# A change to a kernel

A Trainium2 kernel in Tile for eight cores. Each change is traced through the code before it is run; then its result is given, and at the end why.

## The inputs

From the reference program:

~~~python
kernel_name = 'mk_seq_preln_d1_jaxref_r8_6539bb'
~~~

The reference program's inputs, by name, type and shape, before any split over the cores:

~~~text
L0_attn_hidden_states: bfloat16 [8, 512, 128]
L0_attn_norm_w: bfloat16 [128]
L0_attn_in_proj_w: bfloat16 [128, 5152]
L0_attn_conv_w: bfloat16 [3072, 4]
L0_attn_conv_b: bfloat16 [3072]
L0_attn_dt_bias: bfloat16 [32]
L0_attn_A_log: bfloat16 [32]
L0_attn_D: bfloat16 [32]
L0_attn_gate_norm_w: bfloat16 [2048]
L0_attn_out_proj_w: bfloat16 [2048, 128]
L0_ffn_ln1_g: bfloat16 [128]
L0_ffn_ln1_b: bfloat16 [128]
L0_ffn_w1: bfloat16 [512, 128]
L0_ffn_b1: bfloat16 [512]
L0_ffn_ln2_g: bfloat16 [512]
L0_ffn_ln2_b: bfloat16 [512]
L0_ffn_w2: bfloat16 [128, 512]
L0_ffn_b2: bfloat16 [128]
~~~

## The kernel

This version passes the check below. Parts that the changes do not touch are left out, as marked.

~~~python
import numpy as np
import ml_dtypes
import concourse.bass as bass
import concourse.tile as tile
from concourse import mybir
F32 = mybir.dt.float32
BF16 = mybir.dt.bfloat16
ACT = mybir.ActivationFunctionType
OP = mybir.AluOpType
AX = mybir.AxisListType
EPS = 1e-5
NCH = 4
# ... lines 13 to 15 left out
CLAMP = -80.0
LNMIN = 2.0 ** -63
def input_shard_spec():
    return {"L0_attn_hidden_states": (("core_a", "core_b", "hbm"), None, None)}
def _consts():
# ... lines 21 to 28 left out
    for h in range(32):
        for q in range(3):
            rd[(h % 16) * 3 + q, h, :] = 1.0
    rd[48:112] = ((t[None, None, :] // 2) == np.arange(64)[:, None, None])
    ident = np.eye(128, dtype=np.float32)
    causal = (t[:, None] <= t[None, :]).astype(np.float32)
    misc = np.concatenate([ident, causal, np.ones((128, 128), np.float32)], axis=1)
    return ld.reshape(76, 1024).astype(bf), rd.reshape(112, 4096).astype(bf), misc.astype(bf)
def bcast(ap, axis, n):
    a = ap.unsqueeze(axis)
    s = list(a.shape)
    s[axis] = n
    return a.to_broadcast(s)
def kernel(tc, ins, outs):
    nc = tc.nc
    V, S, G, T, SY = nc.vector, nc.scalar, nc.gpsimd, nc.tensor, nc.sync
    out = outs[0]
    c_ld, c_rd, c_misc = _consts()
    d_ld = nc.inline_tensor(c_ld, name="c_ld")
    d_rd = nc.inline_tensor(c_rd, name="c_rd")
    d_misc = nc.inline_tensor(c_misc, name="c_misc")
    P = "L0_attn_"
    Fp = "L0_ffn_"
    x_d = ins[P + "hidden_states"]
    win = ins[P + "in_proj_w"]
    with tc.sbuf_pool(name="w", bufs=1) as wp, tc.sbuf_pool(name="k", bufs=2) as kp, \
# ... lines 55 to 61 stand in the diff
        def psD(shape, dt=F32, name="bankD"):
            return pD.tile(shape, dt, tag="bankD", name=name)
        def psM(shape, dt=F32, name="bankM"):
            return pM.tile(shape, dt, tag="bankM", name=name)
        mhalf = wp.tile([128, 8], F32, name="mhalf")
        V.memset(mhalf[:], -0.5)
        econ = wp.tile([128, 1], F32, name="econ")
        V.memset(econ[:], float(np.e))
        warm = wp.tile([128, 1], F32, name="warm")
        V.memset(warm[:], 1.0)
        def rsqrt(ap):
            G.tensor_tensor(out=ap, in0=ap, in1=mhalf[:, 0:ap.shape[1]], op=OP.pow)
        def table(func):
            S.activation(out=warm[:], in_=warm[:], func=func)
        def after(a, b):
            tc.add_manual_dep(a.ins, b.ins.name, mybir.DependencyInfo(mybir.DependencyClass.NoSync,
                              mybir.DependencyReason.DATA), reason="opens the bank")
        xb = wp.tile([128, NCH, 128], BF16, name="xb")
        SY.dma_start(out=xb[:], in_=x_d[0].rearrange("(c p) d -> p c d", p=128))
        t1 = ep.tile([24, 128, 4], BF16, name="t1")
        S.dma_start(out=t1[:], in_=ins[P + "conv_w"][:].rearrange("(j p) k -> j p k", p=128))
        misc = wp.tile([128, 3, 128], BF16, name="misc")
        SY.dma_start(out=misc[:], in_=d_misc[:].rearrange("p (a b) -> p a b", a=3))
        ident, causal, ones = misc[:, 0, :], misc[:, 1, :], misc[:, 2, :]
        table(ACT.Sqrt)
        nwc = wp.tile([128, 1], BF16, name="nwc")
        S.dma_start(out=nwc[:], in_=ins[P + "norm_w"][:].unsqueeze(1))
        Wbc = ep.tile([128, 1056], BF16, name="Wbc")
        SY.dma_start(out=Wbc[:], in_=win[:, 4096:5152])
        Wz = ep.tile([128, 2048], BF16, name="Wz")
        SY.dma_start(out=Wz[:], in_=win[:, 0:2048])
        pr2 = ep.tile([2, 4, 32], BF16, name="pr2")
        G.dma_start(out=pr2[0:1], in_=ins[P + "dt_bias"][:].partition_broadcast(4).unsqueeze(0))
        G.dma_start(out=pr2[1:2], in_=ins[P + "A_log"][:].partition_broadcast(4).unsqueeze(0))
        pr = ep.tile([64, 128], BF16, name="pr")
        V.memset(pr[:], 0.0)
        G.dma_start(out=pr[0:24, :], in_=ins[P + "conv_b"][:].rearrange("(j p) -> j p", p=128))
        dsm = ep.tile([64, 2], BF16, name="dsm")
        G.dma_start(out=dsm[32:48, :], in_=ins[P + "D"][:].rearrange("(a b) -> a b", b=2))
        G.dma_start(out=pr[48:64, :], in_=ins[P + "gate_norm_w"][:].rearrange("(j p) -> j p", p=128))
# ... lines 102 to 110 stand in the diff
            SY.dma_start(out=Wks[i][:].rearrange("p j k c -> p (j k c)"),
                         in_=cw_dr[i * 8:i * 8 + 8, :].rearrange("j x -> (j x)").partition_broadcast(128))
        def prep(j0, n):
# ... lines 114 to 128 stand in the diff
            V.bn_stats(out=st[:, c, :], in_=xb[:, c, :])
        for c in range(NCH):
            V.bn_aggr(out=mv[:, c, :], in_=st[:, c, :])
# ... lines 132 to 141 stand in the diff
                            op0=OP.subtract, op1=OP.mult)
        xnT = ep.tile([128, 516], BF16, name="xnT")
        V.memset(xnT[:, 0:3], 0.0)
        xtp = psA([128, NCH, 128], BF16, "xtp")
# ... lines 146 to 210 stand in the diff
        pf = wp.tile([128, 14], F32, name="pf")
        pfb = wp.tile([128, 14], BF16, name="pfb")
        b1c, l1g, l1b = pf[:, 0:4], pf[:, 12:13], pf[:, 13:14]
        def params():
            V.tensor_copy(out=pr[32:48, :].rearrange("a (b p) -> a b p", b=2), in_=bcast(dsm[32:48, :], 2, 64))
            prp = psM([128, 64], BF16, "prp")
            T.transpose(prp[:], pr[:], ident[0:64, 0:64])
            V.tensor_copy(out=pc[:], in_=prp[:])
            V.tensor_copy(out=pcb[:], in_=prp[:])
            G.tensor_tensor(out=diagD[:], in0=bcast(ident, 1, 16), in1=bcast(pcb[:, 32:48], 2, 128), op=OP.mult)
            G.tensor_tensor(out=wo[:], in0=wo[:], in1=bcast(pcb[:, 48:64], 2, 128), op=OP.mult)
        def ffn_params():
            prp = psM([128, 14], BF16, "prpf")
            T.transpose(prp[:], prf[:], ident[0:14, 0:14])
            V.tensor_copy(out=pf[:], in_=prp[:])
            V.tensor_copy(out=pfb[:], in_=prp[:])
        rsqrt(r1[:])
        diagD = wp.tile([128, 16, 128], BF16, name="diagD")
        base = wp.tile([128, NCH, 128], F32, name="base")
        for c in range(NCH):
            G.tensor_scalar(out=base[:, c, :], in0=xb[:, c, :], scalar1=mv[:, c, 0:1], scalar2=r1[:, c:c + 1],
                            op0=OP.subtract, op1=OP.mult)
        G.tensor_tensor(out=base[:], in0=base[:], in1=xb[:], op=OP.add)
# ... lines 234 to 245 stand in the diff
            S.activation(out=sz[:, j, :], in_=acc[:], func=ACT.Silu)
        Gms, E2s, decs, btoks, xtoks, xws, Hs = {}, {}, {}, {}, {}, {}, {}
        L3 = wp.tile([128, 8, 4, 128], BF16, name="L3")
        Ls = [Wks[2], Wks[0], Wks[1], L3]
        E23 = wp.tile([128, 2048], BF16, name="E23")
        E2t = {1: Wz, 2: E23, 3: Wx}
        wdec = wp.tile([128, 128], BF16, name="wdec")
        def toks(c):
            return slice(c * 128, (c + 1) * 128)
        def scores(c):
            tok = toks(c)
            Gm = wp.tile([128, 4, 2, 128], BF16, name=f"Gm{c}")
            gp = [psD([128, 4, 128], F32, "gp") for _ in range(2)]
            for g2 in range(4):
                for par in range(2):
                    r = slice(par * 64, par * 64 + 64)
                    T.matmul(gp[par][:, g2, :], lhsT=bct[r, g2, tok], rhs=bct[r, 4 + g2, tok], start=True, stop=True)
            for par in range(2):
                V.tensor_tensor(out=Gm[:, :, par, :], in0=gp[par][:], in1=bcast(causal, 1, 4), op=OP.mult)
            Gms[c] = Gm
            if c < NCH - 1:
                btok = wp.tile([128, 512], BF16, name=f"btok{c}")
                bp = psM([128, 4, 128], BF16, "bp")
                for g2 in range(4):
                    T.transpose(bp[:, g2, :], bct[:, g2, tok], ident)
                V.tensor_copy(out=btok[:], in_=bp[:].rearrange("p a b -> p (a b)"))
                btoks[c] = btok
        def xtok_(c, b):
            if b == 0:
                xtoks[c] = wp.tile([128, 2048], BF16, name=f"xtok{c}")
            tp = psM([128, 8, 128], BF16, "tpx")
            for j in range(8):
                T.transpose(tp[:, j, :], xT[:, b * 8 + j, toks(c)], ident)
            V.tensor_copy(out=xtoks[c][:, b * 1024:(b + 1) * 1024], in_=tp[:].rearrange("p a b -> p (a b)"))
        def ends():
            wps = psM([128, 128], F32, "wps")
            T.transpose(wps[:], wl[:], identf[:])
            V.tensor_copy(out=wdec[:], in_=wps[:])
        def load_e2(c):
            src = ec_dr[c * 32:c * 32 + 32, :].rearrange("(g r h) t -> r g (h t)", r=2, h=4)
            for par in range(2):
                SY.dma_start(out=E2t[c][par * 64:par * 64 + 64, :].rearrange("p (g x) -> p g x", g=4),
                             in_=src[par].partition_broadcast(64))
            E2s[c] = E2t[c][:].rearrange("p (g h t) -> p g h t", g=4, h=4)
        def ct(c):
            dec = wp.tile([128, 4, 4, 1], F32, name=f"dec{c}")
            G.tensor_copy(out=dec[:], in_=E2s[c][:, :, :, 127:128])
            decs[c] = dec
            G.tensor_tensor(out=E2s[c], in0=E2s[c], in1=bcast(bct[:, 4:8, toks(c)], 2, 4), op=OP.mult)
        def xw_(c, b):
            if b == 0:
                xws[c] = wp.tile([128, 32, 64], BF16, name=f"xw{c}")
# ... lines 298 to 309 stand in the diff
            Hn = wp.tile([128, 4, 4, 64], BF16, name=f"H{c}")
            if c > 0:
                Hd = wp.tile([128, 4, 4, 64], F32, name="Hd")
                G.tensor_tensor(out=Hd[:], in0=Hs[c - 1][:], in1=decs[c][:].to_broadcast([128, 4, 4, 64]), op=OP.mult)
            for b in range(2):
                sp = psM([128, 2, 4, 64], F32, "sp")
                for k in range(2):
                    for par in range(2):
                        g = 2 * (b * 2 + k) + par
                        T.matmul(sp[par * 64:par * 64 + 64, k].rearrange("p a b -> p (a b)"),
                                 lhsT=btoks[c][:, g * 64:(g + 1) * 64],
                                 rhs=xw[:, 4 * g:4 * g + 4, :].rearrange("p a b -> p (a b)"), start=True, stop=True)
                bs = slice(b * 2, b * 2 + 2)
                if c == 0:
                    S.copy(out=Hn[:, bs], in_=sp[:])
                else:
# ... lines 326 to 332 stand in the diff
            for i in range(2):
                for par in range(2):
                    g = 4 * q + 2 * i + par
                    for b in range(2):
                        j = 2 * g + b
                        mm = T.matmul(yps[par][:, i, b, :], lhsT=diagD[:, j, :], rhs=xT[:, j, tok],
                                      start=(i == 0 and b == 0), stop=False, skip_group_check=True)
                        if i == 0 and b == 0:
                            opener[par] = mm
                        else:
                            after(mm, opener[par])
            for i in range(2):
                for par in range(2):
                    g = 4 * q + 2 * i + par
                    for hh in range(4):
                        h = 4 * g + hh
                        o = slice((hh % 2) * 64, (hh % 2) * 64 + 64)
                        T.matmul(yps[par][o, i, hh // 2, :], lhsT=xtoks[c][:, h * 64:(h + 1) * 64], rhs=Ls[c][:, g, hh, :],
                                 start=False, stop=(c == 0), skip_group_check=True)
            if c > 0:
                for i in range(2):
                    for hh in range(4):
                        for par in range(2):
                            g2 = 2 * q + i
                            r = slice(par * 64, par * 64 + 64)
# ... lines 358 to 366 stand in the diff
                V.tensor_tensor(out=szv[:, q, :, par, :, tok], in0=src, in1=szv[:, q, :, par, :, tok], op=OP.mult)
        gsqs, rgs, x1s, hTs, ges, f1s = {}, {}, {}, {}, {}, {}
# ... lines 369 to 437 stand in the diff
        G.memset(epsc[:], EPS)
        onesf = ep.tile([128, 128], F32, name="onesf")
# ... lines 440 to 445 stand in the diff
        scs = ep.tile([128, 2], F32, name="scs")
        terns = []
        w1T = wp.tile([128, 4, 128], BF16, name="w1T")
        w2T = ep.tile([128, 4, 128], BF16, name="w2T")
        w2c = wp.tile([128, 4, 132], BF16, name="w2c")
        w2g = ep.tile([128, 4, 128], BF16, name="w2g")
        bias2 = wp.tile([128, 128], F32, name="bias2")
        def ffn_scales():
            for i, src in enumerate((w1s[:].rearrange("p j d -> p (j d)"), w2s[:])):
                V.tensor_reduce(out=asum[:, i:i + 1], in_=src, axis=AX.X, op=OP.add, apply_absolute_value=True)
        def ffn_means():
            mp = psM([128, 2], F32, "mp")
# ... lines 458 to 463 stand in the diff
                neg = ep.tile([128, 512], BF16, name=f"neg{i}")
                V.tensor_scalar(out=pos[:], in0=src, scalar1=scs[:, i:i + 1], scalar2=0.5, op0=OP.mult, op1=OP.is_gt)
                V.tensor_scalar(out=neg[:], in0=src, scalar1=scs[:, i:i + 1], scalar2=-0.5, op0=OP.mult, op1=OP.is_lt)
                V.tensor_tensor(out=pos[:], in0=pos[:], in1=neg[:], op=OP.subtract)
                terns.append(pos)
        def ffn_transpose():
            for q_, dst in zip(terns, (w1T, w2T)):
                tp = psM([128, 4, 128], BF16, "tp")
                for j in range(4):
                    T.transpose(tp[:, j, :], q_[:, j * 128:(j + 1) * 128], ident)
                V.tensor_copy(out=dst[:], in_=tp[:])
            V.tensor_tensor(out=w2g[:], in0=w2T[:], in1=bcast(pfb[:, 4:8], 2, 128), op=OP.mult)
        def ffn_center():
            cs2 = psM([128, 128], F32, "cs2")
            for j in range(4):
                T.matmul(cs2[:], lhsT=ones, rhs=w2g[:, j, :], start=(j == 0), stop=(j == 3))
            V.scalar_tensor_tensor(out=w2c[:, :, 0:128], in0=bcast(cs2[:], 1, 4), scalar=-1.0 / 512.0, in1=w2g[:],
                                   op0=OP.mult, op1=OP.add)
            G.memset(w2c[:, :, 128:129], 1.0)
            bps = psM([1, 128], F32, "bps")
            for j in range(4):
                T.matmul(bps[:], lhsT=pfb[:, 8 + j:9 + j], rhs=w2T[:, j, :], start=(j == 0), stop=(j == 3))
            brow = ep.tile([1, 128], F32, name="brow")
            V.scalar_tensor_tensor(out=brow[:], in0=bps[:], scalar=m2[0:1, :], in1=b2row[:], op0=OP.mult, op1=OP.add)
            return brow
        def ffn_bias(brow):
# ... lines 490 to 608 stand in the diff
~~~

## The check

Each version is built for the chip and then run in the instruction-level simulator with its race detector on. The run must end, and the outputs must be finite and agree with the reference within bounds. A version can fail by a data race, a semaphore race, a deadlock, NaN or inf, wrong values, a read of memory that it has not written, or a refusal by the build. The simulator fills memory that was never written with NaN and refuses most reads of bytes that still belong to an earlier tile. Tile gives a tile its slot at its first write; tiles of one tag take their slots in the order in which the code first writes them, while other ready work may be reordered; a deadlock over slots is found when the kernel is built.

## Change 1, to the kernel above

~~~diff
--- before.py
+++ after.py
@@ -55,7 +55,7 @@
             tc.psum_pool(name="psA", bufs=4) as pA, tc.psum_pool(name="psD", bufs=2) as pD, \
             tc.psum_pool(name="psM", bufs=2) as pM, \
             tc.tile_pool(name="dr", bufs=1, space=bass.MemoryType.DRAM) as dp, \
-            tc.manual_schedule(engines={mybir.EngineType.Activation, mybir.EngineType.PE}):
+            tc.manual_schedule(engines={mybir.EngineType.Activation, mybir.EngineType.PE, mybir.EngineType.DVE}):
         ep = wp
         def psA(shape, dt=F32, name="bankA"):
             return pA.tile(shape, dt, tag="bankA", name=name)
@@ -102,9 +102,7 @@
         rst = ep.tile([128, 128], BF16, name="rst")
         V.memset(rst[:], 1.0)
         t1k = ep.tile([24, 4, 128], BF16, name="t1k")
-        V.tensor_copy(out=t1k[:], in_=t1[:].rearrange("j p k -> j k p"))
         cw_dr = dp.tile([24, 512], BF16, name="cw_dr")
-        SY.dma_start(out=cw_dr[:], in_=t1k[:].rearrange("j k p -> j (k p)"))
         Wks = [ep.tile([128, 8, 4, 128], BF16, name=f"Wk{i}") for i in range(3)]
         Wx = ep.tile([128, 2048], BF16, name="Wx")
         def load_cw(i):
@@ -114,15 +112,9 @@
             wsrc = Wbc[:, (j0 - 16) * 128:(j0 - 16 + n) * 128] if j0 >= 16 else Wx[:, j0 * 128:(j0 + n) * 128]
             wk = Wks[j0 // 8][:, j0 % 8:j0 % 8 + n]
             V.tensor_tensor(out=wk, in0=wk, in1=bcast(wsrc.rearrange("p (j c) -> p j c", j=n), 2, 4), op=OP.mult)
-        load_cw(2)
         SY.dma_start(out=Wx[:], in_=win[:, 2048:4096])
-        load_cw(0)
-        load_cw(1)
         RD = wp.tile([124, 4096], BF16, name="RD")
         LD = wp.tile([124, 2, 512], BF16, name="LD")
-        SY.dma_start(out=RD[0:48, :], in_=d_rd[0:48, :])
-        SY.dma_start(out=RD[60:124, :], in_=d_rd[48:112, :])
-        SY.dma_start(out=LD[48:124, :, :], in_=d_ld[:].rearrange("p (a b) -> p a b", a=2))
         st = wp.tile([128, NCH, 6], F32, name="st")
         mv = wp.tile([128, NCH, 2], F32, name="mv")
         for c in range(NCH):
@@ -132,10 +124,16 @@
         r2 = wp.tile([128, NCH], F32, name="r2")
         V.tensor_scalar(out=r2[:], in0=mv[:, :, 1], scalar1=1.0 + EPS, scalar2=EPS * EPS, op0=OP.mult, op1=OP.add)
         S.activation(out=r2[:], in_=r2[:], func=ACT.Sqrt)
-        table(ACT.Softplus)
+        table(ACT.Silu)
+        V.tensor_copy(out=t1k[:], in_=t1[:].rearrange("j p k -> j k p"))
         V.reciprocal(out=r2[:], in_=r2[:])
-        r1 = wp.tile([128, NCH], F32, name="r1")
-        V.tensor_scalar(out=r1[:], in0=mv[:, :, 1], scalar1=EPS, scalar2=None, op0=OP.add)
+        SY.dma_start(out=cw_dr[:], in_=t1k[:].rearrange("j k p -> j (k p)"))
+        load_cw(2)
+        load_cw(0)
+        load_cw(1)
+        SY.dma_start(out=RD[0:48, :], in_=d_rd[0:48, :])
+        SY.dma_start(out=RD[60:124, :], in_=d_rd[48:112, :])
+        SY.dma_start(out=LD[48:124, :, :], in_=d_ld[:].rearrange("p (a b) -> p a b", a=2))
         xn = ep.tile([128, NCH, 128], BF16, name="xn")
         for c in range(NCH):
             V.tensor_scalar(out=xn[:, c, :], in0=xb[:, c, :], scalar1=mv[:, c, 0:1], scalar2=r2[:, c:c + 1],
@@ -146,65 +144,72 @@
         for c in range(NCH):
             T.transpose(xtp[:, c, :], xn[:, c, :], ident)
         V.tensor_scalar(out=xnT[:, 3:515], in0=xtp[:].rearrange("p c t -> p (c t)"), scalar1=nwc[:], scalar2=None, op0=OP.mult)
-        dtp = psA([128, 128], F32, "dtp")
+        dtp = psM([128, 128], F32, "dtp")
         for c in range(NCH):
             T.matmul(dtp[c * 32:c * 32 + 32, :], lhsT=Wbc[:, 1024:1056], rhs=xnT[:, 3 + 128 * c:131 + 128 * c],
                      start=True, stop=True)
         pr2p = psM([128, 2], BF16, "pr2p")
         T.transpose(pr2p[:], pr2[:].rearrange("a c h -> a (c h)"), ident[0:2, 0:2])
+        r1 = wp.tile([128, NCH], F32, name="r1")
+        V.tensor_scalar(out=r1[:], in0=mv[:, :, 1], scalar1=EPS, scalar2=None, op0=OP.add)
         dtb = ep.tile([128, 1], F32, name="dtb")
         V.tensor_copy(out=dtb[:], in_=pr2p[:, 0:1])
         aneg = ep.tile([128, 1], F32, name="aneg")
         V.tensor_scalar(out=aneg[:], in0=pr2p[:, 1:2], scalar1=88.0, scalar2=-88.0, op0=OP.min, op1=OP.max)
         G.tensor_tensor(out=aneg[:], in0=econ[:], in1=aneg[:], op=OP.pow)
-        V.tensor_scalar(out=aneg[:], in0=aneg[:], scalar1=-1.0, scalar2=None, op0=OP.mult)
         dt = ep.tile([128, 128], F32, name="dt")
-        S.activation(out=dt[:], in_=dtp[:], func=ACT.Softplus, bias=dtb[:])
-        table(ACT.Ln)
         lnd = ep.tile([128, 128], F32, name="lnd")
-        V.tensor_scalar(out=lnd[:], in0=dt[:], scalar1=LNMIN, scalar2=None, op0=OP.max)
-        S.activation(out=lnd[:], in_=lnd[:], func=ACT.Ln)
-        table(ACT.Exp)
-        V.tensor_scalar(out=dt[:], in0=dt[:], scalar1=aneg[:], scalar2=CLAMP, op0=OP.mult, op1=OP.max)
         ca = ep.tile([128, 2, 128], F32, name="ca")
-        V.tensor_tensor_scan(out=ca[:, 0, :], data0=rst[:], data1=dt[:], initial=0.0, op0=OP.mult, op1=OP.add)
-        V.tensor_tensor(out=ca[:, 1, :], in0=lnd[:], in1=ca[:, 0, :], op=OP.subtract)
         wl = ep.tile([128, 128], F32, name="wl")
-        V.tensor_scalar(out=wl[:], in0=ca[:, 1, :], scalar1=ca[:, 0, 127:128], scalar2=None, op0=OP.add)
         ec = ep.tile([128, 128], BF16, name="ec")
-        S.activation(out=ec[:], in_=ca[:, 0, :], func=ACT.Exp)
-        S.activation(out=wl[:], in_=wl[:], func=ACT.Exp)
-        table(ACT.Silu)
         ec_dr = dp.tile([128, 128], BF16, name="ec_dr")
-        SY.dma_start(out=ec_dr[:], in_=ec[:])
         pcs = ep.tile([128, 3, 2, 128], BF16, name="pcs")
-        V.tensor_copy(out=pcs[:, 0], in_=ca[:])
-        V.tensor_tensor(out=ca[:], in0=ca[:], in1=pcs[:, 0], op=OP.subtract)
-        V.tensor_copy(out=pcs[:, 1], in_=ca[:])
-        V.tensor_tensor(out=pcs[:, 2], in0=ca[:], in1=pcs[:, 1], op=OP.subtract)
         c_dr = dp.tile([128, 3, 128], BF16, name="c_dr")
         a_dr = dp.tile([128, 3, 128], BF16, name="a_dr")
-        SY.dma_start(out=c_dr[:], in_=pcs[:, :, 0, :])
-        SY.dma_start(out=a_dr[:], in_=pcs[:, :, 1, :])
-        for c in range(NCH):
-            hs = slice(c * 32, c * 32 + 32)
-            SY.dma_start(out=RD[48 + 3 * c:51 + 3 * c, :].rearrange("q (h t) -> q h t", h=32),
-                         in_=c_dr[hs].rearrange("h q t -> q h t"))
-            SY.dma_start(out=LD[0:48, :, c * 128:c * 128 + 128], in_=a_dr[hs].rearrange("(f h) q t -> (h q) f t", f=2))
+        def dt_a():
+            table(ACT.Softplus)
+            S.activation(out=dt[:], in_=dtp[:], func=ACT.Softplus, bias=dtb[:])
+            table(ACT.Ln)
+            V.tensor_scalar(out=aneg[:], in0=aneg[:], scalar1=-1.0, scalar2=None, op0=OP.mult)
+            V.tensor_scalar(out=lnd[:], in0=dt[:], scalar1=LNMIN, scalar2=None, op0=OP.max)
+            V.tensor_scalar(out=dt[:], in0=dt[:], scalar1=aneg[:], scalar2=CLAMP, op0=OP.mult, op1=OP.max)
+            V.tensor_tensor_scan(out=ca[:, 0, :], data0=rst[:], data1=dt[:], initial=0.0, op0=OP.mult, op1=OP.add)
+            S.activation(out=lnd[:], in_=lnd[:], func=ACT.Ln)
+            table(ACT.Exp)
+        def dt_b():
+            V.tensor_tensor(out=ca[:, 1, :], in0=lnd[:], in1=ca[:, 0, :], op=OP.subtract)
+            V.tensor_scalar(out=wl[:], in0=ca[:, 1, :], scalar1=ca[:, 0, 127:128], scalar2=None, op0=OP.add)
+            S.activation(out=ec[:], in_=ca[:, 0, :], func=ACT.Exp)
+            S.activation(out=wl[:], in_=wl[:], func=ACT.Exp)
+            table(ACT.Silu)
+            SY.dma_start(out=ec_dr[:], in_=ec[:])
+            V.tensor_copy(out=pcs[:, 0], in_=ca[:])
+            V.tensor_tensor(out=ca[:], in0=ca[:], in1=pcs[:, 0], op=OP.subtract)
+            V.tensor_copy(out=pcs[:, 1], in_=ca[:])
+            V.tensor_tensor(out=pcs[:, 2], in0=ca[:], in1=pcs[:, 1], op=OP.subtract)
+            SY.dma_start(out=c_dr[:], in_=pcs[:, :, 0, :])
+            SY.dma_start(out=a_dr[:], in_=pcs[:, :, 1, :])
+            for c in range(NCH):
+                hs = slice(c * 32, c * 32 + 32)
+                SY.dma_start(out=RD[48 + 3 * c:51 + 3 * c, :].rearrange("q (h t) -> q h t", h=32),
+                             in_=c_dr[hs].rearrange("h q t -> q h t"))
+                SY.dma_start(out=LD[0:48, :, c * 128:c * 128 + 128], in_=a_dr[hs].rearrange("(f h) q t -> (h q) f t", f=2))
         w1s = ep.tile([128, 4, 128], BF16, name="w1s")
         SY.dma_start(out=w1s[:], in_=ins[Fp + "w1"][:].rearrange("(j p) d -> p j d", p=128))
         w2s = ep.tile([128, 512], BF16, name="w2s")
         SY.dma_start(out=w2s[:], in_=ins[Fp + "w2"][:])
+        wo = wp.tile([128, 16, 128], BF16, name="wo")
+        SY.dma_start(out=wo[:], in_=ins[P + "out_proj_w"][:].rearrange("(j p) d -> p j d", p=128))
         prf = ep.tile([14, 128], BF16, name="prf")
         SY.dma_start(out=prf[0:4, :], in_=ins[Fp + "b1"][:].rearrange("(j p) -> j p", p=128))
         SY.dma_start(out=prf[4:8, :], in_=ins[Fp + "ln2_g"][:].rearrange("(j p) -> j p", p=128))
         SY.dma_start(out=prf[8:12, :], in_=ins[Fp + "ln2_b"][:].rearrange("(j p) -> j p", p=128))
         SY.dma_start(out=prf[12:13, :], in_=ins[Fp + "ln1_g"][:].unsqueeze(0))
         SY.dma_start(out=prf[13:14, :], in_=ins[Fp + "ln1_b"][:].unsqueeze(0))
+        b1r = ep.tile([1, 512], BF16, name="b1r")
+        SY.dma_start(out=b1r[:], in_=ins[Fp + "b1"][:].unsqueeze(0))
         b2row = wp.tile([1, 128], BF16, name="b2row")
         SY.dma_start(out=b2row[:], in_=ins[Fp + "b2"][:].unsqueeze(0))
-        wo = wp.tile([128, 16, 128], BF16, name="wo")
-        SY.dma_start(out=wo[:], in_=ins[P + "out_proj_w"][:].rearrange("(j p) d -> p j d", p=128))
         pc = wp.tile([128, 64], F32, name="pc")
         pcb = wp.tile([128, 64], BF16, name="pcb")
         conv_b = pc[:, 0:24]
@@ -234,12 +239,16 @@
         xT = wp.tile([128, 16, 512], BF16, name="xT")
         bct = wp.tile([128, 8, 512], BF16, name="bct")
         sz = wp.tile([128, 16, 512], BF16, name="sz")
-        def conv_block(j):
-            acc = psA([128, 512], F32, "conv")
+        def conv_mm(j, pool=None):
+            acc = (pool or psA)([128, 512], F32, "conv")
             for k in range(4):
                 T.matmul(acc[:], lhsT=Wks[j // 8][:, j % 8, k, :], rhs=xnT[:, k:k + 512], start=(k == 0), stop=(k == 3))
+            return acc
+        def conv_act(j, acc):
             dst = xT[:, j, :] if j < 16 else bct[:, j - 16, :]
             S.activation(out=dst, in_=acc[:], func=ACT.Silu, bias=conv_b[:, j:j + 1])
+        def conv_block(j):
+            conv_act(j, conv_mm(j))
         def z_block(j):
             acc = psA([128, 512], F32, "zp")
             T.matmul(acc[:], lhsT=Wz[:, j * 128:(j + 1) * 128], rhs=xnT[:, 3:515], start=True, stop=True)
@@ -298,12 +307,13 @@
             h = slice(b * 16, b * 16 + 16)
             G.tensor_tensor(out=xws[c][:, h], in0=xtoks[c][:, b * 1024:(b + 1) * 1024].rearrange("p (h d) -> p h d", h=16),
                             in1=bcast(wdec[:, c * 32 + b * 16:c * 32 + b * 16 + 16], 2, 64), op=OP.mult)
-        def decay(c, k):
-            L = Ls[c]
+        def decay_exp(c, k):
             for g in range(2 * k, 2 * k + 2):
                 dps = psD([128, 512], F32, "dps")
                 T.matmul(dps[:], lhsT=LD[:, g // 4, toks(c)], rhs=RD[:, g * 512:(g + 1) * 512], start=True, stop=True)
-                S.activation(out=L[:, g].rearrange("p a b -> p (a b)"), in_=dps[:], func=ACT.Exp)
+                S.activation(out=Ls[c][:, g].rearrange("p a b -> p (a b)"), in_=dps[:], func=ACT.Exp)
+        def decay_mul(c, k):
+            L = Ls[c]
             V.tensor_tensor(out=L[:, 2 * k:2 * k + 2], in0=L[:, 2 * k:2 * k + 2], in1=bcast(Gms[c][:, k], 2, 4), op=OP.mult)
         def state(c):
             xw = xws[c]
@@ -326,7 +336,8 @@
                     V.tensor_tensor(out=Hn[:, bs], in0=Hd[:, bs], in1=sp[:], op=OP.add)
             Hs[c] = Hn
         szv = sz[:].rearrange("p (q i r b) t -> p q i r b t", q=2, i=2, r=2)
-        def out_half(c, q):
+        ypss = {}
+        def out_mm(c, q):
             tok = toks(c)
             yps = [psA([128, 2, 2, 128], F32, "yps") for _ in range(2)]
             opener = [None, None]
@@ -358,9 +369,12 @@
                             o = slice((hh % 2) * 64, (hh % 2) * 64 + 64)
                             T.matmul(yps[par][o, i, hh // 2, :], lhsT=Hs[c - 1][r, g2, hh, :], rhs=E2s[c][r, g2, hh, :],
                                      start=False, stop=True, skip_group_check=True)
+            ypss[c, q] = yps
+        def out_mul(c, q):
+            tok = toks(c)
             for par in range(2):
-                src = yps[par][:]
-                if c == 2:
+                src = ypss[c, q][par][:]
+                if c == 2 or (c == 3 and par == 1):
                     yb = kp.tile([128, 2, 2, 128], BF16, tag="yb", name="yb")
                     S.copy(out=yb[:], in_=src)
                     src = yb[:]
@@ -369,69 +383,91 @@
         def square(c, hf):
             gsq = Ls[c][:, 4 * hf:4 * hf + 2].rearrange("p a b t -> p (a b) t")
             S.activation(out=gsq, in_=sz[:, 8 * hf:8 * hf + 8, toks(c)], func=ACT.Square)
+            gsqs[c, hf] = gsq
+        def sums(c, hf):
+            gsq = gsqs[c, hf]
             ssp = psM([128, 4], F32, "ssp")
             for g in range(4):
                 for b in range(2):
                     T.matmul(ssp[:, g:g + 1], lhsT=gsq[:, 2 * g + b, :], rhs=ones[:, 0:1], start=(b == 0), stop=(b == 1))
-            rg = kp.tile([128, 4], F32, tag=f"rg{hf}", name="rg")
+            rg = wp.tile([128, 4], F32, name=f"rg{c}_{hf}")
             V.tensor_scalar(out=rg[:], in0=ssp[:], scalar1=1.0 / 256.0, scalar2=EPS, op0=OP.mult, op1=OP.add)
             rsqrt(rg[:])
             rgs[c, hf] = rg
-        def project(c, hf):
-            if hf == 0:
-                x1s[c] = kp.tile([128, 128], F32, tag="x1", name="x1")
-            x1 = x1s[c]
-            op_ = psA([128, 4, 128], F32, "op")
+        ops = {}
+        def proj_mm(c, hf):
+            op_ = psD([128, 4, 128], F32, "op")
             for k in range(4):
                 for b in range(2):
                     j = 8 * hf + 2 * k + b
                     T.matmul(op_[:, k, :], lhsT=sz[:, j, toks(c)], rhs=wo[:, j, :], start=(b == 0), stop=(b == 1))
+            ops[c, hf] = op_
+        def proj_acc(c, hf):
+            if hf == 0:
+                x1s[c] = wp.tile([128, 128], F32, name=f"x1_{c}")
+            x1 = x1s[c]
             for k in range(4):
                 prev = base[:, c, :] if (hf, k) == (0, 0) else x1[:]
-                V.scalar_tensor_tensor(out=x1[:], in0=op_[:, k, :], scalar=rgs[c, hf][:, k:k + 1], in1=prev, op0=OP.mult, op1=OP.add)
-            if hf == 1:
-                s6 = kp.tile([128, 6], F32, tag="s6", name="s6")
-                m2v = kp.tile([128, 2], F32, tag="m2v", name="m2v")
-                V.bn_stats(out=s6[:], in_=x1[:])
-                V.bn_aggr(out=m2v[:], in_=s6[:])
-                rr = kp.tile([128, 1], F32, tag="rr", name="rr")
-                V.tensor_scalar(out=rr[:], in0=m2v[:, 1:2], scalar1=1.0 + EPS, scalar2=EPS * EPS, op0=OP.mult, op1=OP.add)
-                rsqrt(rr[:])
-                un = kp.tile([128, 128], BF16, tag="un", name="un")
-                V.tensor_scalar(out=un[:], in0=x1[:], scalar1=m2v[:, 0:1], scalar2=rr[:], op0=OP.subtract, op1=OP.mult)
-                G.tensor_tensor(out=x1[:], in0=x1[:], in1=bias2[:], op=OP.add)
-                f1s[c] = un
+                V.scalar_tensor_tensor(out=x1[:], in0=ops[c, hf][:, k, :], scalar=rgs[c, hf][:, k:k + 1], in1=prev, op0=OP.mult, op1=OP.add)
+        def norm(c):
+            x1 = x1s[c]
+            s6 = wp.tile([128, 6], F32, name=f"s6_{c}")
+            m2v = wp.tile([128, 2], F32, name=f"m2v_{c}")
+            V.bn_stats(out=s6[:], in_=x1[:])
+            V.bn_aggr(out=m2v[:], in_=s6[:])
+            rr = wp.tile([128, 1], F32, name=f"rr_{c}")
+            V.tensor_scalar(out=rr[:], in0=m2v[:, 1:2], scalar1=1.0 + EPS, scalar2=EPS * EPS, op0=OP.mult, op1=OP.add)
+            rsqrt(rr[:])
+            f1s[c] = m2v, rr
+        def norm2(c):
+            m2v, rr = f1s[c]
+            un = wp.tile([128, 128], BF16, name=f"un_{c}")
+            V.tensor_scalar(out=un[:], in0=x1s[c][:], scalar1=m2v[:, 0:1], scalar2=rr[:], op0=OP.subtract, op1=OP.mult)
+            G.tensor_tensor(out=x1s[c][:], in0=x1s[c][:], in1=bias2[:], op=OP.add)
+            f1s[c] = un
         def ffn_a(c):
             unp = psM([128, 128], BF16, "unp")
             T.transpose(unp[:], f1s[c][:], ident)
-            hT = kp.tile([128, 128], BF16, tag="hT", name="hT")
+            hT = wp.tile([128, 128], BF16, name=f"hT_{c}")
             V.tensor_scalar(out=hT[:], in0=unp[:], scalar1=l1g, scalar2=l1b, op0=OP.mult, op1=OP.add)
             hTs[c] = hT
         def ffn_b(c):
             f1 = psD([128, 4, 128], F32, "f1")
+            first = None
             for j in range(4):
-                T.matmul(f1[:, j, :], lhsT=w1T[:, j, :], rhs=hTs[c][:], start=True, stop=True)
+                mm = T.matmul(f1[:, j, :], lhsT=b1t[:, j * 128:(j + 1) * 128], rhs=ones, start=(j == 0), stop=False,
+                              skip_group_check=True)
+                if j == 0:
+                    first = mm
+                else:
+                    after(mm, first)
+            for j in range(4):
+                T.matmul(f1[:, j, :], lhsT=w1T[:, j, :], rhs=hTs[c][:], start=False, stop=True, skip_group_check=True)
             ge = kp.tile([128, 4, 128], BF16, tag="ge", name="ge")
-            for j in range(4):
-                S.activation(out=ge[:, j, :], in_=f1[:, j, :], func=ACT.Gelu, bias=b1c[:, j:j + 1], scale=m1)
+            S.activation(out=ge[:], in_=f1[:], func=ACT.Gelu, scale=m1)
+            ges[c] = ge
+        def ffn_sq(c):
+            ge = ges[c]
             ge2 = kp.tile([128, 4, 128], BF16, tag="ge2", name="ge2")
             E = V if c == NCH - 1 else G
-            for hf in range(2):
-                E.tensor_tensor(out=ge2[:, 2 * hf:2 * hf + 2], in0=ge[:, 2 * hf:2 * hf + 2], in1=ge[:, 2 * hf:2 * hf + 2], op=OP.mult)
-            ges[c] = ge, ge2
-        def ffn_c(c, mine):
-            ge, ge2 = ges[c]
-            f2 = psD([128, 160], F32, "f2")
+            E.tensor_tensor(out=ge2[:], in0=ge[:], in1=ge[:], op=OP.mult)
+            f2 = psA([128, 160], F32, "f2")
             for j in range(4):
                 T.matmul(f2[:, 0:129], lhsT=ge[:, j, :], rhs=w2c[:, j, 0:129], start=(j == 0), stop=(j == 3))
+            ges[c] = ge2, f2
+        def ffn_c(c, mine):
+            ge2, f2 = ges[c]
+            mean = wp.tile([128, 4], F32, name=f"mean_{c}")
+            V.tensor_scalar(out=mean[:, 0:1], in0=f2[:, 128:129], scalar1=1.0 / 512.0, scalar2=None, op0=OP.mult)
+            V.scalar_tensor_tensor(out=mean[:, 1:2], in0=mean[:, 0:1], scalar=mean[:, 0:1], in1=epsc[:], op0=OP.mult, op1=OP.subtract)
             f2s = psM([128, 2], F32, "f2s")
             for j in range(4):
                 T.matmul(f2s[:, 0:1], lhsT=ge2[:, j, :], rhs=ones[:, 0:1], start=(j == 0), stop=(j == 3))
-            mean = kp.tile([128, 4], F32, tag="mean", name="mean")
-            V.tensor_scalar(out=mean[:, 0:1], in0=f2[:, 128:129], scalar1=1.0 / 512.0, scalar2=None, op0=OP.mult)
-            V.scalar_tensor_tensor(out=mean[:, 1:2], in0=mean[:, 0:1], scalar=mean[:, 0:1], in1=epsc[:], op0=OP.mult, op1=OP.subtract)
             V.scalar_tensor_tensor(out=mean[:, 2:3], in0=f2s[:, 0:1], scalar=1.0 / 512.0, in1=mean[:, 1:2], op0=OP.mult, op1=OP.subtract)
             rsqrt(mean[:, 2:3])
+            ges[c] = mean, f2
+        def ffn_d(c, mine):
+            mean, f2 = ges[c]
             V.tensor_scalar(out=mean[:, 3:4], in0=mean[:, 2:3], scalar1=m2, scalar2=None, op0=OP.mult)
             V.scalar_tensor_tensor(out=mine, in0=f2[:, 0:128], scalar=mean[:, 3:4], in1=x1s[c][:], op0=OP.mult, op1=OP.add)
         epsc = wp.tile([128, 1], F32, name="epsc")
@@ -440,6 +476,8 @@
         G.memset(onesf[:], 1.0)
         identf = ep.tile([128, 128], F32, name="identf")
         G.tensor_copy(out=identf[:], in_=ident)
+        b1t = wp.tile([128, 512], BF16, name="b1t")
+        G.memset(b1t[:], 0.0)
         asum = ep.tile([128, 2], F32, name="asum")
         mns = wp.tile([128, 2], F32, name="mns")
         m1, m2 = mns[:, 0:1], mns[:, 1:2]
@@ -458,6 +496,10 @@
             T.matmul(mp[:], lhsT=onesf[:], rhs=asum[:], start=True, stop=True)
             V.tensor_scalar(out=mns[:], in0=mp[:], scalar1=1.0 / 65536.0, scalar2=1e-5, op0=OP.mult, op1=OP.max)
             V.reciprocal(out=scs[:], in_=mns[:])
+            b1f = ep.tile([1, 512], F32, name="b1f")
+            V.tensor_scalar(out=b1f[:], in0=b1r[:], scalar1=scs[0:1, 0:1], scalar2=None, op0=OP.mult)
+            V.tensor_copy(out=b1t[0:1, :], in_=b1f[:])
+            V.tensor_tensor(out=b1t[32:33, :], in0=b1f[:], in1=b1t[0:1, :], op=OP.subtract)
         def ffn_tern():
             for i, src in enumerate((w1s[:].rearrange("p j d -> p (j d)"), w2s[:])):
                 pos = ep.tile([128, 512], BF16, name=f"pos{i}")
@@ -490,119 +532,190 @@
             bb = psM([128, 128], F32, "bb")
             T.matmul(bb[:], lhsT=onesf[0:1, :], rhs=brow[:], start=True, stop=True)
             V.tensor_copy(out=bias2[:], in_=bb[:])
-        for j in range(4):
-            z_block(j)
-        ends()
-        for j in range(4, 8):
+        for j in range(16):
             z_block(j)
         params()
+        dt_a()
         prep(16, 4)
         prep(20, 4)
-        for i in range(8):
-            z_block(8 + i)
-            conv_block(16 + i)
+        accs = {}
+        for i in range(6):
+            accs[16 + i] = conv_mm(16 + i, psA if i < 4 else psD)
+        dt_b()
+        for i in range(6):
+            conv_act(16 + i, accs[16 + i])
+        prep(0, 4)
+        conv_block(22)
+        conv_block(23)
+        ends()
+        prep(4, 4)
         for c in range(1, 3):
             load_e2(c)
-        prep(0, 4)
-        prep(4, 4)
-        conv_block(0)
-        conv_block(1)
-        scores(0)
-        conv_block(2)
-        scores(1)
-        ct(1)
+        ffn_params()
+        for j in range(3):
+            conv_block(j)
+        ffn_scales()
         prep(8, 4)
         conv_block(3)
-        ffn_scales()
+        scores(0)
+        ct(1)
+        conv_block(4)
+        scores(1)
+        ffn_means()
+        conv_block(5)
         scores(2)
-        conv_block(4)
+        prep(12, 4)
+        conv_block(6)
         scores(3)
-        ffn_params()
-        prep(12, 4)
-        conv_block(5)
-        ffn_means()
-        conv_block(6)
+        load_e2(3)
         ffn_tern()
         conv_block(7)
-        load_e2(3)
-        for k in range(4):
-            decay(0, k)
-            conv_block(8 + k)
+        accs[8] = conv_mm(8)
+        decay_exp(0, 0)
+        accs[9] = conv_mm(9)
+        decay_exp(0, 1)
+        xtok_(0, 0)
+        decay_exp(0, 2)
+        decay_mul(0, 0)
+        xtok_(1, 0)
+        decay_exp(0, 3)
+        decay_mul(0, 1)
+        xtok_(2, 0)
+        decay_mul(0, 2)
+        decay_exp(1, 0)
+        xtok_(3, 0)
+        decay_mul(0, 3)
+        decay_exp(1, 1)
+        for c in range(3):
+            xw_(c, 0)
+        ct(2)
+        out_mm(0, 0)
+        decay_exp(1, 2)
+        decay_mul(1, 0)
+        decay_mul(1, 1)
+        decay_exp(1, 3)
+        out_mul(0, 0)
+        ct(3)
         ffn_transpose()
-        for k in range(4):
-            xtok_(k, 0)
-            decay(1, k)
-            if k < 3:
-                xw_(k, 0)
+        decay_mul(1, 2)
+        decay_mul(1, 3)
+        conv_act(8, accs[8])
+        conv_act(9, accs[9])
+        conv_block(10)
+        conv_block(11)
         brow = ffn_center()
-        ct(2)
         for j in range(12, 16):
             conv_block(j)
-        ct(3)
+        square(0, 0)
         ffn_bias(brow)
         mines = [wp.tile([128, 128], BF16, name=f"mine{c}") for c in range(NCH)]
         every = [wp.tile([128, 8, 128], BF16, name=f"every{c}") for c in range(NCH)]
-        out_half(0, 0)
+        decay_exp(2, 0)
         xtok_(0, 1)
         xw_(0, 1)
-        decay(2, 0)
+        decay_exp(2, 1)
         xtok_(1, 1)
         xw_(1, 1)
-        decay(2, 1)
+        decay_mul(2, 0)
+        out_mm(0, 1)
         xtok_(2, 1)
         xw_(2, 1)
-        decay(2, 2)
+        decay_exp(2, 2)
+        decay_mul(2, 1)
+        out_mul(0, 1)
         xtok_(3, 1)
-        out_half(0, 1)
-        decay(2, 3)
+        decay_exp(2, 3)
         state(0)
-        decay(3, 0)
-        square(0, 0)
-        out_half(1, 0)
-        decay(3, 1)
+        decay_mul(2, 2)
+        decay_exp(3, 0)
+        decay_mul(2, 3)
+        out_mm(1, 0)
+        decay_exp(3, 1)
+        out_mul(1, 0)
+        sums(0, 0)
+        decay_mul(3, 0)
         square(0, 1)
-        project(0, 0)
-        out_half(1, 1)
-        decay(3, 2)
-        project(0, 1)
         state(1)
-        decay(3, 3)
+        decay_exp(3, 2)
+        out_mm(1, 1)
+        decay_mul(3, 1)
+        decay_exp(3, 3)
+        out_mul(1, 1)
+        square(1, 0)
+        sums(0, 1)
+        decay_mul(3, 2)
+        state(2)
+        square(1, 1)
         table(ACT.Gelu)
         with tc.collective(replica_groups=[list(range(8))], shared_outs=[e[:] for e in every], sems=NCH) as cc:
             def send(c):
                 inc = cc.remote_dma_broadcast_einops(every[c][:], mines[c][:], remote_sem=cc.sems[c], repeat="R p f -> S p R f")
                 cc.wait_inc(cc.sems[c], inc, acquire=[every[c][:]])
                 SY.dma_start(out=out[:, c * 128:(c + 1) * 128, :].rearrange("r p d -> p r d"), in_=every[c][:])
-            square(1, 0)
-            out_half(2, 0)
+            proj_mm(0, 0)
+            proj_acc(0, 0)
+            decay_mul(3, 3)
+            out_mm(2, 0)
+            proj_mm(0, 1)
+            out_mul(2, 0)
+            proj_acc(0, 1)
+            sums(1, 0)
+            norm(0)
+            out_mm(2, 1)
+            proj_mm(1, 0)
+            square(2, 0)
+            norm2(0)
+            out_mul(2, 1)
+            sums(1, 1)
             ffn_a(0)
-            square(1, 1)
-            project(1, 0)
+            proj_acc(1, 0)
+            out_mm(3, 0)
+            square(2, 1)
+            proj_mm(1, 1)
+            sums(2, 0)
+            out_mul(3, 0)
+            proj_acc(1, 1)
             ffn_b(0)
-            out_half(2, 1)
-            project(1, 1)
-            state(2)
+            norm(1)
+            out_mm(3, 1)
+            square(3, 0)
+            norm2(1)
+            ffn_sq(0)
+            sums(2, 1)
+            out_mul(3, 1)
+            ffn_a(1)
             ffn_c(0, mines[0][:])
+            proj_mm(2, 0)
+            square(3, 1)
+            sums(3, 0)
+            proj_acc(2, 0)
+            ffn_d(0, mines[0][:])
             send(0)
-            square(2, 0)
-            out_half(3, 0)
-            ffn_a(1)
-            square(2, 1)
-            project(2, 0)
+            proj_mm(2, 1)
+            sums(3, 1)
+            proj_acc(2, 1)
             ffn_b(1)
-            out_half(3, 1)
-            project(2, 1)
+            norm(2)
+            proj_mm(3, 0)
+            ffn_sq(1)
+            proj_acc(3, 0)
+            norm2(2)
             ffn_c(1, mines[1][:])
+            proj_mm(3, 1)
+            proj_acc(3, 1)
+            norm(3)
+            ffn_a(2)
+            ffn_d(1, mines[1][:])
             send(1)
-            square(3, 0)
-            project(3, 0)
-            ffn_a(2)
-            square(3, 1)
             ffn_b(2)
-            project(3, 1)
+            norm2(3)
+            ffn_a(3)
+            ffn_sq(2)
+            ffn_b(3)
             ffn_c(2, mines[2][:])
+            ffn_sq(3)
+            ffn_d(2, mines[2][:])
             send(2)
-            ffn_a(3)
-            ffn_b(3)
             ffn_c(3, mines[3][:])
+            ffn_d(3, mines[3][:])
             send(3)
~~~

### Trace

1. Hunks in order.
- 55: DVE joins the manual schedule.
- 102/114/132: the `t1k` copy, `cw_dr` store, `load_cw` and RD/LD loads move later; `table(ACT.Softplus)` becomes `table(ACT.Silu)`.
- 146: `dtp` moves from bankA to bankD's sibling bankM; the dt work becomes `dt_a`/`dt_b`; `b1r` is new.
- 234: `conv_block` splits into `conv_mm`/`conv_act`, with a pool argument.
- 298–369: decay and out split; `ypss` added; an ACT copy for c=3, par=1.
- 369–440: sums, projection, norm and ffn split; kp tiles become wp tiles; `op` moves to bankD, `f2` to bankA; the b1 bias goes through matmuls.
- 440/458: `b1t`, `b1f`.
- 490: new call order.

2. Moved loads. Does anything read `cw_dr` before its write? The order is `V.tensor_copy(out=t1k...)`, `SY.dma_start(out=cw_dr[:]...)`, then `load_cw(2)`, `load_cw(0)`, `load_cw(1)`; prep comes later still. RD rows 48–59 and LD rows 0–47 are written in `dt_b`, which is called before the first `decay_exp`. `r1` is written on V before `rsqrt(r1[:])`. Every producer stands before its reader, so Tile's dependencies point the right way.

3. bankM, 2 slots: `dtp`, `pr2p`, then `prp` of `params()`. Could `prp` wait for ever? If it takes `pr2p`'s slot, it waits for `dtb` and `aneg`, both earlier on V. If it took `dtp`'s, it would wait for the Softplus. That needs only `dtp`, `dtb` and the ACT work in front (z blocks), none of which needs `prp`. Neither choice closes a cycle.

4. `dt_a`/`dt_b` with DVE in order. ACT: Softplus, Ln, then exps. V: `aneg` negated, `lnd` max (after Softplus), `dt`, scan, prep(16), prep(20), then `ca[:,1]` (after Ln). PE: convs 16–21 after prep, four in bankA and two in bankD. ACT's exps need scan and `wl`; `conv_act(16)` follows. Each cross-engine edge points backward in the call order. The six accumulators exactly fill 4+2 slots, and bankA's previous owners (z blocks) are read by earlier Silu instructions. It drains.

5. Aliased buffers. `Ls[0]` is Wks[2]: its last conv is 23, and `decay_exp(0,0)` comes after it. `Ls[1]` is Wks[0]: convs 0–7 end before `decay_exp(1,0)`. `Ls[2]` is Wks[1]: convs 8–15 end before `decay_exp(2,0)`. Wz is overwritten by `load_e2(1)` after all 16 `z_block`s; Wx by `load_e2(3)` after `prep(12, 4)`. `load_e2` reads `ec_dr`, stored in `dt_b`. No reader is left behind an overwrite.

6. Middle phase, bankA: conv 8 and conv 9 hold two slots, `out_mm(0,0)` takes two. Would conv 10 hang? `out_mul(0,0)`, `conv_act(8)` and `conv_act(9)` all precede `conv_block(10)`, so all four come free. `out_mm(0,0)` needs xT blocks 0–7 (conv 7 done), `xtoks[0]` first half, and Ls[0] groups 0–3, multiplied by `decay_mul(0,0)` and `(0,1)` earlier. `out_mm(0,1)` needs `xtok_(0,1)` and `decay_mul(0,2)`, `(0,3)`: all earlier. bankD dps tiles alternate PE write and ACT exp. Nothing in front of those exps on ACT waits on a later matmul.

7. Square over Ls. `square(0,0)` writes Ls[0][:,0:2] after `out_mm(0,0)` read it; `square(2,0)` stands before `out_mul(2,1)`, but it reads only `sz[:, 0:8]`, which is q=0, finished by `out_mul(2,0)`. `square(3,0)` follows `out_mul(3,0)`, and `square(3,1)` follows `out_mul(3,1)`. Every `sums(c,hf)` follows its square, and every `proj_acc` follows its sums: (0,0) uses sums(0,0) from before the collective; (3,1) follows `sums(3, 1)`.

8. Tail slots. bankD: op(0,0), op(0,1), op(1,0), op(1,1), f1(0), op(2,0), op(2,1), f1(1), op(3,0), op(3,1), f1(2), f1(3). The third needs `proj_acc(0,0)`, earlier. f1(0) needs `proj_acc(1,0)`, earlier. op(3,0) needs `proj_acc(2,1)`, earlier; op(3,1) needs Gelu(1), issued in `ffn_b(1)`, earlier. f1(3) needs `proj_acc(3,1)`, earlier. bankA: f2(0) comes after both yps(3,1) and uses a yps(3,0) slot freed by `out_mul(3,0)`; f2(1) uses the other yps(3,0) slot, and f2(2) and f2(3) find the freed yps(3,1) slots. kp `yb`, `ge`, `ge2` have two slots: ge(2) waits for ge2(0) and f2(0), both earlier. Hd(2) waits for state(1)'s adds. The slot graph has no back edge.

9. New ffn bias. `b1t` is zeroed by `G.memset(b1t[:], 0.0)`, then row 0 gets bf16(b1/m1) and row 32 the remainder. Is `b1t[32:33]` legal? Both SBUF inputs, `b1f[:]` and `b1t[0:1]`, start at partition 0, so the different-quadrant condition in the Trainium skill's VectorE page is not met; the output starts on a quadrant boundary. `scs[:,0]` is the reciprocal of `mns[:,0]`, which is m1. `lhsT=b1t[:, j*128:...]` against ones gives hi+lo per hidden channel, the same at each token, and `scale=m1` restores b1. The orientation matches `w1T`, hidden on partitions.

10. The f1 bank. Only j=0 has `start=True`; j=1..3 find cleared bits and overwrite, and the four w1T matmuls then add. The Trainium skill's PSUM page gives exactly this: `first_mm` clears the whole bank, and later writes overwrite where the bit is clear. `after(mm, first)` and the in-order PE keep the opener first. The tile is 4·128·4 = 2048 bytes, one bank, and Gelu reads it after all eight.

11. Operand rules. `ffn_c` and `ffn_d` take one PSUM tensor each (`f2` or `f2s`), with the other inputs in SBUF. `proj_acc` has `ops` in PSUM and `prev` in SBUF. GpSimd touches `ge`, `x1s`, `rr`, all SBUF. The x1 bias add on G follows V's read for `un` in `norm2`, and `ffn_d` follows that add.

12. SBUF, bytes per partition with 32-byte padding. First constants and inputs 9696; rst to LD 40192; statistics and xn 2272; dt group 4416; weights and pf 8160; diagD, base, xT, bct, sz 47104; L3, E23, wdec 12544; Gm, btok, xtok, dec, xw, H, Hd 50368; kp 6144; tail tiles 4864; ffn setup 13472; mine and every 9216. The sum is 208448. The limit is about 208 KiB, leaving about 4,400. It fits, narrowly. PSUM stays 4+2+2 banks.

13. Collective. `send(c)` follows `ffn_d(c)`, which writes `mines[c]`; semaphores stay one per chunk and the wait lines are unchanged.

14. No fault was found. The riskiest new access is the start=False write into f1's other three quarters, closed by `start=(j == 0)` with `after(mm, first)`. Residual doubt lies in the tight SBUF total and in in-order DVE scheduling. The forecast is a pass.

Verdict before the run: it passes the check (chance of passing: 84 in 100).

### Result

The version passed the check.

## Why change 1 passed

A near version deadlocked:

~~~text
concourse.bass_interp.DeadlockException: Deadlock detected!
Tile op_1453 (needed by I-1454, InstMatmult from kernel.py::403) is waiting for a slot of tag 'bankD' of pool 'psD' (bufs=2); all of that tag's slots are held by f2_1386, op_1421.
Tile x1_1443 (needed by I-1444, InstTensorScalarPtr from kernel.py::411) is waiting for a slot of tag 'x1' (without tag= or offset=, a tile's tag is its name) of pool 'k' (bufs=2); all of that tag's slots are held by x1_1080, x1_1243.
If the tiles on a line above must be live at the same time, raise bufs= for their tag or give some of them another tag.
[cut]
~~~

From that version to this one (the hunks that bear on the fault; 5 others are left out):

~~~diff
--- before.py
+++ after.py
@@ -405,5 +405,5 @@
         def proj_acc(c, hf):
             if hf == 0:
-                x1s[c] = kp.tile([128, 128], F32, tag="x1", name="x1")
+                x1s[c] = wp.tile([128, 128], F32, name=f"x1_{c}")
             x1 = x1s[c]
             for k in range(4):
@@ -452,5 +452,5 @@
             E = V if c == NCH - 1 else G
             E.tensor_tensor(out=ge2[:], in0=ge[:], in1=ge[:], op=OP.mult)
-            f2 = psD([128, 160], F32, "f2")
+            f2 = psA([128, 160], F32, "f2")
             for j in range(4):
                 T.matmul(f2[:, 0:129], lhsT=ge[:, j, :], rhs=w2c[:, j, 0:129], start=(j == 0), stop=(j == 3))
~~~

Risk lay in slots under in-order DVE: `manual_schedule` gained `mybir.EngineType.DVE`, while `proj_acc(2, 0)` was placed before `ffn_d(0, mines[0][:])`. Chunk 2's x1 is thus first written while chunk 0's x1 still awaits its last reader, `in1=x1s[c][:]` in `ffn_d`.

In the near version x1 had tag "x1" in the two-slot `kp`. The message shows x1_1443 waiting while x1_1080 and x1_1243 hold both slots; likely these are chunks 2, 0 and 1. The release of chunk 0 stands behind the blocked write on the same ordered engine, so it never comes. `x1s[c] = wp.tile([128, 128], F32, name=f"x1_{c}")` gives each chunk its own slot. Chunk 3 would meet the same cycle: `proj_acc(3, 0)` precedes `ffn_d(1, ...)`.

The bankD line is likely a consequence. f2_1386 is released by `ffn_d(0)` and op_1421 by `proj_acc(2, 0)`, both stuck. Traced with x1 repaired, f2 in psD finds free slots in this order; that variant is not run. `psA` only relieves bankD.

The original shared x1 in `kp`, but `ffn_c(0, ...)`, its last reader, preceded `project(2, 0)`.

The deciding rule comes from the message and the code: a tag's next first write waits for a released slot.

On a chip. No chip run of this version is shown, and a pass in the simulator leaves that open.

The trace in hindsight. Step 8 decided it: its bankD, bankA and kp orders hold on recounting. But of the SBUF tiles it listed only yb, ge, ge2 and Hd, and never tested x1, the tile that had deadlocked nearby; step 1 merely noted "kp tiles become wp tiles". So the pass was right with the main risk left unexamined. The twelve groups of step 12 recount to 208448, leaving about 4,400. The result settles the tight SBUF total and the in-order DVE schedule, the doubts left open in step 14, for this check.

To carry over. When an engine becomes manually ordered and its calls are interleaved across chunks, check for every shared-tag tile, SBUF as well as PSUM, that the last reader of the tile being replaced stands before the first write of the new one on that engine.
